# Layer-3 weight loading and first row chunks moved into the softmax phase; weight split done in place and spread over more steps

A Trainium2 kernel in raw Bass, reviewed for correctness before it was run.

## The reference

~~~python
import numpy as np
import jax
import jax.numpy as jnp
def _softmax(x, axis=-1):
    return jax.nn.softmax(x, axis=axis)
def _gelu(x):
    return jax.nn.gelu(x, approximate=True)
def _silu(x):
    return jax.nn.silu(x)
def _sigmoid(x):
    return jax.nn.sigmoid(x)
def _layernorm(x, axis=-1, eps=1e-05):
    m = jnp.mean(x, axis=axis, keepdims=True)
    v = jnp.var(x, axis=axis, keepdims=True)
    return (x - m) / jnp.sqrt(v + eps)
def _scatter_add(tgt, idx, src, axis=0):
    return tgt.at[idx].add(src)
def _segment_sum(src, seg, n):
    return jax.ops.segment_sum(src, seg, n)
kernel_name = 'mk_gnn_resnorm_d4_gnn_r8_c5eed4'
def setup_inputs(seed: int=0):
    np.random.seed(seed)
    _w = jnp.asarray
    def _rec_inputs():
        import jax
        import jax.numpy as jnp
        _gk = jax.random.key(seed)
        x = -8.776e-05 + 1 * jax.random.normal(jax.random.fold_in(_gk, 1), (6250, 256), jnp.float32)
        src = jax.random.randint(jax.random.fold_in(_gk, 2), (100000,), 0, 6250, jnp.int32)
        dst = jax.random.randint(jax.random.fold_in(_gk, 3), (100000,), 0, 6250, jnp.int32)
        _o = jnp.argsort(dst, stable=True)
        src = src[_o]
        dst = dst[_o]
        edge_attr_3 = -1.09012e-05 + 0.99985 * jax.random.normal(jax.random.fold_in(_gk, 12), (100000, 3), jnp.float32)
        edge_type_16 = jax.random.randint(jax.random.fold_in(_gk, 14), (100000,), 0, 16, jnp.int32)
        edge_type_20 = jax.random.randint(jax.random.fold_in(_gk, 15), (100000,), 0, 20, jnp.int32)
        edge_type_32 = jax.random.randint(jax.random.fold_in(_gk, 16), (100000,), 0, 32, jnp.int32)
        edge_weight1 = jax.random.uniform(jax.random.fold_in(_gk, 17), (100000, 1), jnp.float32, 0.0, 0.999998)
        return (x, src, dst, edge_attr_3, edge_type_16, edge_type_20, edge_type_32, edge_weight1)
    x, src, dst, edge_attr_3, edge_type_16, edge_type_20, edge_type_32, edge_weight1 = _rec_inputs()
    def _L0_gnn_setup():
        import jax, jax.numpy as jnp
        import numpy as np
        N_NODES = 2500
        N_EDGES = 40000
        IN_DIM = 256
        OUT_DIM = 256
        NUM_RELS = 32
        NUM_BASES = 8
        key = jax.random.key(seed)
        k1, k2, k3, k4, k5, k6, k7 = jax.random.split(key, 7)
        h = jax.random.normal(k1, (N_NODES, IN_DIM), dtype=jnp.float32)
        src = jax.random.randint(k2, (N_EDGES,), 0, N_NODES, dtype=jnp.int32)
        dst = jax.random.randint(k3, (N_EDGES,), 0, N_NODES, dtype=jnp.int32)
        rel_type = jax.random.randint(k4, (N_EDGES,), 0, NUM_RELS, dtype=jnp.int32)
        norm = jax.random.uniform(k5, (N_EDGES, 1), dtype=jnp.float32)
        scale_w = np.sqrt(2.0) * np.sqrt(6.0 / (IN_DIM + OUT_DIM))
        bases = jax.random.uniform(k6, (NUM_BASES, IN_DIM, OUT_DIM), dtype=jnp.float32, minval=-scale_w, maxval=scale_w)
        scale_c = np.sqrt(2.0) * np.sqrt(6.0 / (NUM_RELS + NUM_BASES))
        w_comp = jax.random.uniform(k7, (NUM_RELS, NUM_BASES), dtype=jnp.float32, minval=-scale_c, maxval=scale_c)
        return {'h': h, 'src': src, 'dst': dst, 'rel_type': rel_type, 'norm': norm, 'bases': bases, 'w_comp': w_comp}
    _L0_gnn_all = _L0_gnn_setup()
    _L0_gnn_in = {k: v for k, v in _L0_gnn_all.items() if k in ('bases', 'w_comp')}
    del _L0_gnn_all
    def _L1_gnn_setup():
        import jax, jax.numpy as jnp
        import numpy as np
        N_NODES = 6250
        N_EDGES = 100000
        NUM_RELS = 16
        FEAT = 256
        OUT = 256
        key = jax.random.key(seed)
        ks = jax.random.split(key, 7)
        h = jax.random.normal(ks[0], (N_NODES, FEAT), dtype=jnp.float32)
        norm = jax.random.uniform(ks[1], (N_EDGES, 1), dtype=jnp.float32)
        weight = jax.random.normal(ks[2], (NUM_RELS, FEAT, OUT), dtype=jnp.float32) * 0.05
        gate_weight = jax.random.normal(ks[3], (NUM_RELS, FEAT, 1), dtype=jnp.float32) * 0.05
        src = jax.random.randint(ks[4], (N_EDGES,), 0, N_NODES)
        dst = jax.random.randint(ks[5], (N_EDGES,), 0, N_NODES)
        rel_type = jax.random.randint(ks[6], (N_EDGES,), 0, NUM_RELS)
        return {'h': h, 'norm': norm, 'weight': weight, 'gate_weight': gate_weight, 'src': src, 'dst': dst, 'rel_type': rel_type}
    _L1_gnn_all = _L1_gnn_setup()
    _L1_gnn_in = {k: v for k, v in _L1_gnn_all.items() if k in ('weight', 'gate_weight')}
    del _L1_gnn_all
    def _L2_gnn_setup():
        import jax, jax.numpy as jnp
        import numpy as np
        N = 6250
        E = 50000
        IN = 256
        H = 8
        D = 32
        EF = 3
        key = jax.random.key(seed)
        ks = jax.random.split(key, 8)
        x = jax.random.normal(ks[0], (N, IN), dtype=jnp.float32)
        edge_index = jax.random.randint(ks[1], (2, E), 0, N, dtype=jnp.int64)
        edge_attr = jax.random.normal(ks[2], (E, EF), dtype=jnp.float32)
        W = jax.random.normal(ks[3], (H * D, IN), dtype=jnp.float32) * np.float32(np.sqrt(2.0 / (IN + H * D)))
        a_src = jax.random.normal(ks[4], (H, D), dtype=jnp.float32) * np.float32(np.sqrt(2.0 / (H + D)))
        a_dst = jax.random.normal(ks[5], (H, D), dtype=jnp.float32) * np.float32(np.sqrt(2.0 / (H + D)))
        edge_W = jax.random.normal(ks[6], (H * D, EF), dtype=jnp.float32) * np.float32(np.sqrt(2.0 / (EF + H * D)))
        edge_b = jnp.zeros((H * D,), dtype=jnp.float32)
        bias = jnp.zeros((H * D,), dtype=jnp.float32)
        return {'x': x, 'W': W, 'a_src': a_src, 'a_dst': a_dst, 'edge_W': edge_W, 'edge_b': edge_b, 'bias': bias, 'edge_attr': edge_attr, 'edge_index': edge_index}
    _L2_gnn_all = _L2_gnn_setup()
    _L2_gnn_in = {k: v for k, v in _L2_gnn_all.items() if k in ('W', 'a_src', 'a_dst', 'edge_W', 'edge_b', 'bias')}
    del _L2_gnn_all
    def _L3_gnn_setup():
        import jax, jax.numpy as jnp
        import numpy as np
        N_NODES = 1250
        N_EDGES = 40000
        NUM_RELS = 20
        IN_FEAT = 256
        OUT_FEAT = 256
        key = jax.random.key(seed)
        k1, k2, k3, k4, k5, k6 = jax.random.split(key, 6)
        h = jax.random.normal(k1, (N_NODES, IN_FEAT), dtype=jnp.float32)
        gain = float(np.sqrt(2.0))
        limit = gain * float(np.sqrt(6.0 / (IN_FEAT + OUT_FEAT)))
        weight = jax.random.uniform(k2, (NUM_RELS, IN_FEAT, OUT_FEAT), dtype=jnp.float32, minval=-limit, maxval=limit)
        norm = jax.random.uniform(k3, (N_EDGES, 1), dtype=jnp.float32)
        edge_src = jax.random.randint(k4, (N_EDGES,), 0, N_NODES, dtype=jnp.int32)
        edge_dst = jax.random.randint(k5, (N_EDGES,), 0, N_NODES, dtype=jnp.int32)
        rel_type = jax.random.randint(k6, (N_EDGES,), 0, NUM_RELS, dtype=jnp.int32)
        return {'h': h, 'weight': weight, 'norm': norm, 'edge_src': edge_src, 'edge_dst': edge_dst, 'rel_type': rel_type}
    _L3_gnn_all = _L3_gnn_setup()
    _L3_gnn_in = {k: v for k, v in _L3_gnn_all.items() if k in ('weight',)}
    del _L3_gnn_all
    return {'x': x, 'src': src, 'dst': dst, 'edge_attr_3': edge_attr_3, 'edge_type_16': edge_type_16, 'edge_type_20': edge_type_20, 'edge_type_32': edge_type_32, 'edge_weight1': edge_weight1, 'L0_gnn_bases': _L0_gnn_in['bases'], 'L0_gnn_w_comp': _L0_gnn_in['w_comp'], 'L1_gnn_weight': _L1_gnn_in['weight'], 'L1_gnn_gate_weight': _L1_gnn_in['gate_weight'], 'L2_gnn_W': _L2_gnn_in['W'], 'L2_gnn_a_src': _L2_gnn_in['a_src'], 'L2_gnn_a_dst': _L2_gnn_in['a_dst'], 'L2_gnn_edge_W': _L2_gnn_in['edge_W'], 'L2_gnn_edge_b': _L2_gnn_in['edge_b'], 'L2_gnn_bias': _L2_gnn_in['bias'], 'L3_gnn_weight': _L3_gnn_in['weight']}
def reference(x, src, dst, edge_attr_3, edge_type_16, edge_type_20, edge_type_32, edge_weight1, L0_gnn_bases, L0_gnn_w_comp, L1_gnn_weight, L1_gnn_gate_weight, L2_gnn_W, L2_gnn_a_src, L2_gnn_a_dst, L2_gnn_edge_W, L2_gnn_edge_b, L2_gnn_bias, L3_gnn_weight):
    import jax
    import jax.numpy as jnp
    def _L0_gnn_ref(h, src, dst, rel_type, norm, bases, w_comp):
        import jax, jax.numpy as jnp
        import numpy as np
        N_NODES = 2500
        N_EDGES = 40000
        IN_DIM = 256
        OUT_DIM = 256
        NUM_RELS = 32
        NUM_BASES = 8
        weight = jnp.einsum('rb,bio->rio', w_comp, bases)
        xw = jnp.einsum('ni,rio->nro', h, weight)
        msg = xw[src, rel_type] * norm
        out = jax.ops.segment_sum(msg, dst, num_segments=h.shape[0])
        return jax.nn.relu(out)
    def _L1_gnn_ref(h, norm, weight, gate_weight, src, dst, rel_type):
        import jax, jax.numpy as jnp
        import numpy as np
        N_NODES = 6250
        N_EDGES = 100000
        NUM_RELS = 16
        FEAT = 256
        OUT = 256
        n_nodes = h.shape[0]
        all_msg = jnp.einsum('nf,rfo->rno', h, weight)
        msg = all_msg[rel_type, src] * norm
        all_gate = jnp.einsum('nf,rf->rn', h, gate_weight[..., 0])
        gate = jax.nn.sigmoid(all_gate[rel_type, src])[:, None]
        msg = msg * gate
        agg = jax.ops.segment_sum(msg, dst, num_segments=n_nodes)
        return jax.nn.relu(agg)
    def _L2_gnn_ref(x, W, a_src, a_dst, edge_W, edge_b, bias, edge_attr, edge_index):
        import jax, jax.numpy as jnp
        import numpy as np
        N = 6250
        E = 50000
        IN = 256
        H = 8
        D = 32
        EF = 3
        n = x.shape[0]
        h = (x @ W.T).reshape(n, H, D)
        src, dst = (edge_index[0], edge_index[1])
        h_src = h[src]
        h_dst = h[dst]
        alpha = jnp.einsum('ehd,hd->eh', h_src, a_src) + jnp.einsum('ehd,hd->eh', h_dst, a_dst)
        enc = jax.nn.relu(edge_attr @ edge_W.T + edge_b).reshape(-1, H, D)
        alpha = alpha + jnp.sum(enc * h_dst, axis=-1)
        alpha = jnp.where(alpha >= 0, alpha, 0.2 * alpha)
        amax = jax.ops.segment_max(alpha, dst, num_segments=n)
        ex = jnp.exp(alpha - amax[dst])
        denom = jax.ops.segment_sum(ex, dst, num_segments=n)
        attn = ex / jnp.maximum(denom[dst], 1e-10)
        out = jax.ops.segment_sum(h_src * attn[..., None], dst, num_segments=n)
        return out.reshape(n, H * D) + bias
    def _L3_gnn_ref(h, weight, norm, edge_src, edge_dst, rel_type):
        import jax, jax.numpy as jnp
        import numpy as np
        N_NODES = 1250
        N_EDGES = 40000
        NUM_RELS = 20
        IN_FEAT = 256
        OUT_FEAT = 256
        h_all = jnp.einsum('ni,rio->nro', h, weight)
        msg = h_all[edge_src, rel_type] * norm
        agg = jax.ops.segment_sum(msg, edge_dst, num_segments=h.shape[0])
        return jax.nn.relu(agg)
    edge_index = jnp.stack([src, dst])
    x = _layernorm(x + _L0_gnn_ref(x, src, dst, edge_type_32, edge_weight1, L0_gnn_bases, L0_gnn_w_comp), axis=-1)
    x = _layernorm(x + _L1_gnn_ref(x, edge_weight1, L1_gnn_weight, L1_gnn_gate_weight, src, dst, edge_type_16), axis=-1)
    x = _layernorm(x + _L2_gnn_ref(x, L2_gnn_W, L2_gnn_a_src, L2_gnn_a_dst, L2_gnn_edge_W, L2_gnn_edge_b, L2_gnn_bias, edge_attr_3, edge_index), axis=-1)
    x = _layernorm(x + _L3_gnn_ref(x, L3_gnn_weight, edge_weight1, src, dst, edge_type_20), axis=-1)
    return x
_drawn_inputs = setup_inputs
def setup_inputs(seed=0):
    import zlib
    import numpy as np
    out = dict(_drawn_inputs(seed))
    spreads = {'L2_gnn_edge_b': (0.0, 0.1), 'L2_gnn_bias': (0.0, 0.1)}
    factors = {}
    for name, (base, spread) in spreads.items():
        noise = np.random.default_rng([zlib.crc32(name.encode()), seed]).standard_normal(out[name].shape)
        drawn = base * np.exp(spread * noise) if base else spread * noise
        out[name] = jnp.asarray(drawn.astype(out[name].dtype))
    for name, factor in factors.items():
        out[name] = (out[name] * factor).astype(out[name].dtype)
    return out
~~~

## The kernel before

This version passed the check below.

Parts that the change does not touch are left out, as marked.

~~~python
from contextlib import ExitStack
import concourse.bass as bass
from concourse import mybir
F32 = mybir.dt.float32
F32R = mybir.dt.float32r
I32 = mybir.dt.int32
U8 = mybir.dt.uint8
BF16 = mybir.dt.bfloat16
ALU = mybir.AluOpType
ACT = mybir.ActivationFunctionType
AX = mybir.AxisListType
P = 128
D = 256
HEADS, HD = 8, 32
HROW = HEADS * (HD + 1)
GROW = HEADS + D
W2C = D + 2 * HEADS
BASES = 8
R0, R1, R3 = 32, 16, 20
BIG = 1.0e30
EPS = 1e-5
G = 8
U = 2 * G
RH = 4
RU = RH * G
FIELDS = 9
DST, SRC, T32, T16, T20, NORM, ATTR = range(7)
def build(nc, x, edges, dst_last, bases, w_compT, w1, gate1T, w2, w2T, a_src, a_dst, edge_wT,
          edge_b, bias2, w3, ident_one, out, stop=None):
    N = out.shape[0]
    NWIN = x.shape[0] // P
    NW1 = -(-N // P)
    TILES = edges.shape[0]
    STEPS = TILES + NW1 - 1
    SLOT = -(-STEPS // NW1)
    KP = -(-STEPS // RU) * RU
    KC = -(-KP // P)
    ITERS = KP // U
    RITERS = KP // RU
    QS = P // HEADS
    QM = KP // QS
    NSC = KP * HEADS
    BLK = 4
    EDGES = NW1 - 1
    PAIRS = 2 * EDGES
    INNER = TILES - EDGES
    LEAD = 2 * EDGES
    TURN = -(-(TILES - LEAD) // NW1)
    COL = PAIRS - EDGES
# ... lines 50 to 52 left out
    table = nc.dram_tensor("table", (NW1 * P, R0 * D), F32).ap()
    attr_dram = nc.dram_tensor("attr_dram", (KC * P, 9, P), BF16).ap()
    place_dram = nc.dram_tensor("place_dram", (KP // G + 1, G * P), BF16).ap()
    rows_dram = nc.dram_tensor("rows_dram", (KP // G, P, G * GROW), F32).ap()
    ex_dram = nc.dram_tensor("ex_dram", (P, QM // BLK, QS, BLK * HEADS), F32).ap()
    x3_dram = nc.dram_tensor("x3_dram", (NW1 * P, D), F32).ap()
    table3 = nc.dram_tensor("table3", (NW1 * P, R3 * D), F32).ap()
    gat_table = nc.dram_tensor("gat_table", (NW1 * P, GROW), F32).ap()
    table1 = nc.dram_tensor("table1", (NW1 * P, R1 * D), F32).ap()
    step_src = nc.dram_tensor("step_src", (P, KP), F32).ap()
    step_dst = nc.dram_tensor("step_dst", (P, KP), F32).ap()
    walk_dst = nc.dram_tensor("walk_dst", (P, KP), F32).ap()
    x1_dram = nc.dram_tensor("x1_dram", (NW1 * P, D), F32).ap()
    x2_dram = nc.dram_tensor("x2_dram", (NW1 * P, D), F32).ap()
    with ExitStack() as ctx:
        def sb(name, shape, dt=F32):
            return ctx.enter_context(nc.sbuf_tensor(name, shape, dt))
        def sb_both(name, shape):
            with nc.sbuf_tensor(name, shape, F32) as plain:
                pass
            return plain, sb(name + "_r", shape, F32R)
        def sem(name):
            return ctx.enter_context(nc.semaphore(name))
        XF = sb("X", [P, max(NWIN * D, NW1 * GROW)])
        X = XF[:, 0:NWIN * D].rearrange("p (w c) -> p w c", c=D)
# ... lines 78 to 100 left out
        S = sb("S", [P, G, HEADS])
# ... lines 102 to 107 left out
        ps = ctx.enter_context(nc.psum_tensor("ps", [P, 8, 512], F32))
        WF = 2 * R1 * D
# ... lines 110 to 114 left out
        BW = BASES * D
        OS = 8
        CC = R0 * OS
        OQ = D // (4 * OS)
        NSB = NWIN // 2
# ... lines 120 to 125 left out
        SLOTS = 9
# ... lines 127 to 146 left out
        CH = 4
        CHUNKS = KP // CH
        WS = 2 * R3 * D
        S_BANKS = R3 * D // 512
# ... lines 151 to 153 left out
        s_iota = ps[:, 7, 0:P]
        SBANKS = 3
        HALVES = -(-STEPS // 2)
        HW_ = 2 * GROW
        s_row_high = [t.rearrange("p (s c) -> p s c", c=GROW) for t in (
            A_r[:, 2 * NSC + 16 - HW_:2 * NSC + 16], work_r[:, 1152:1152 + HW_], srcf_r[:, 0:HW_], type_words_r[:, 0:HW_])]
        s_row_low = [ring_r[:, m * 2:m * 2 + 2, :] for m in range(U // 2)]
        s_xt_high_of, s_xt_low_of = (work_r[:, at:at + 512].rearrange("p (u c n) -> p u c n", u=2, c=2) for at in (128, 640))
        s_ex = work[:, 0:4 * CH * HEADS].rearrange("p (c k h) -> p c k h", c=4, h=HEADS)
        s_high = W_r[:, 0:WS].rearrange("p (c n) -> p c n", c=2)
        s_low = A_r[:, 0:WS].rearrange("p (c n) -> p c n", c=2)
        s_unit = [A[:, WS:WS + WS // 4], W[:, WS:WS + WS // 4]]
        s_raw = [u[:, 0:1024].rearrange("p (c n) -> p c n", c=2) for u in s_unit]
        assert WS + WS // 4 <= 2 * NSC + 16 - HW_ and HW_ <= 3 * KP // 4 and 4 * CH * HEADS <= 128
        assert KP % CH == 0 and BLK == CH and WS + WS // 4 <= 2 * NSC and S_BANKS % 2 == 0
        NR = U
        SB = 3
        last_acc = A[:, 0:NWIN * D].rearrange("p (w c) -> p w c", c=D)
        last_marks = W[:, 0:G * P].rearrange("p (s e) -> p s e", e=P)
        ROWS = N - (NW1 - 1) * P
        f_ring = ring[:, 0:NR, 0:D]
        f_halves = W_r[:, WF:WF + 6 * 2 * D].rearrange("p (s t c) -> p s t c", t=2, c=D)
        NH = 6
        f_marks = W[:, WF + 6 * 2 * D:WF + 6 * 2 * D + G * P].rearrange("p (s e) -> p s e", e=P)
        f_high = W_r[:, 0:WF].rearrange("p (c n) -> p c n", c=2)
# ... lines 179 to 191 left out
        F_LOWS = [(0, 1), (0, 3), (0, 6), (0, 9), (0, 12), (1, 4), (1, 8), (1, 10)]
        F_TICKS = (1, 2, 4, 6, 8, 9, 11, 13)
        assert TURN == 14
        BANK_TICKS = [1 + b * 15 // (R3 * D // 512) for b in range(R3 * D // 512)]
# ... lines 196 to 260 left out
        L_TURNS = [(k, w, q) for k in range(NSB) for w in range(blocks_of(k)) for q in range(OQ)]
        L_AT = {turn: t for t, turn in enumerate(L_TURNS)}
        L_BASES = {L_AT[k, 0, 0] + 8 + 2 * q: ((k + 1, q), (k + 1, q + 1)) for k in range(NSB - 1) for q in range(0, OQ, 2)}
        C0 = 5
        U_EARLY = [24, 42, 45, 48, 53, 57]
        U_ITEMS = (U_EARLY + [t for c in range(KC) for t in (16 * (C0 + c) + 9, 16 * (C0 + c) + 14)] +
# ... lines 267 to 273 left out
        W_STEPS = [step for g in range(TILES) for step in ([("pair", g)] if g < PAIRS else []) + ([("inner", g - EDGES)] if g >= EDGES else [])]
        W_AT = {step: n for n, step in enumerate(W_STEPS)}
        W_TICK = [[W_AT[step] for step in (("pair", g), ("inner", g - EDGES)) if step in W_AT] for g in range(TILES)]
# ... lines 277 to 308 left out
            sem("a_" + n) for n in ("targets", "ones", "encps", "relu", "hd", "prod", "red", "alpha"))
        a_attr = [sem(f"a_attr{h}") for h in range(2)]
        a_spill = [sem(f"a_spill{h}") for h in range(RH)]
        m_copied, m_turned, m_evac, m_below, m_exp, m_back, m_out, m_cols, m_row, m_kept = (sem("m_" + n) for n in (
            "copied", "turned", "evac", "below", "exp", "back", "out", "cols", "row", "kept"))
        QB = QM // BLK
        s_row = [sem(f"s_row{c}") for c in range(U // CH)]
        s_ex_in = [sem(f"s_ex_in{c}") for c in range(4)]
        s_exp, s_weighed, s_marked, s_done, s_added, s_ln = (sem("s_" + n) for n in ("exp", "weighed", "marked", "done", "added", "ln"))
        s_split_high, s_split_low = (sem("s_split_" + n) for n in ("high", "low"))
        s_w_high, s_w_low, s_xt_high, s_xt_ready, s_bank_full, s_bank_free = (
            sem("s_" + n) for n in ("w_high", "w_low", "xt_high", "xt_ready", "bank_full", "bank_free"))
        s_raw_in, s_unit_free = ([sem(f"s_{n}{u}") for u in range(2)] for n in ("raw_in", "unit_free"))
        PHASES = ([("layer0", None)] + [("fused", walk0), ("gat", walk1)] +
                  [("scores", None), ("softmax", None),
                   ("sum", None), ("last", walk3)])
        if stop is not None:
            PHASES = PHASES[:stop]
        def run(eng, parts):
            for n, (name, what) in enumerate(PHASES):
                if name in parts:
                    parts[name](what)
                eng.drain().then_inc(bar, 1)
                eng.wait_ge(bar, 5 * (n + 1))
        head_count = [0]
# ... lines 334 to 341 left out
        def _(sp):
# ... lines 343 to 345 left out
            def layer0_transfers(_):
                rows = table.rearrange("(w p) (t c) -> w t p c", p=P, t=2)
                x_rows = x.rearrange("(k w p) c -> k p w c", p=P, w=2)
                def load_x(k):
                    if k >= 2:
                        sp.wait_ge(l_turned, k - 1)
# ... lines 352 to 406 left out
            def fused_transfers(_):
# ... lines 408 to 411 left out
                def place_of(k):
# ... lines 413 to 415 left out
                    at[k] = reg
                def load_x(k):
                    place_of(k)
                    sp.dma_start(f_xin[:, k % 2, :], x_rows[bass.ds(at[k], 1)].squeeze(0)).then_inc(f_x_in[k % 2], 16)
# ... lines 420 to 449 left out
            def gat_transfers(wk):
                x1_rows = x1_dram.rearrange("(w p) c -> w p c", p=P)
                x2_rows = x2_dram.rearrange("(w p) c -> w p c", p=P)
                at = {}
                def load_x(k):
                    _, (reg,) = nc.values_load_multi_w_load_instructions(
                        order[0:1, k:k + 1], engines=[sp.engine], min_val=0, max_val=NW1 - 1,
# ... lines 457 to 463 left out
                for k in range(NW1):
# ... lines 465 to 471 left out
                    sp.wait_ge(g_row, k + 1)
                    sp.dma_start(gat_rows[bass.ds(at[k], 1)].squeeze(0), gat_stage[:, k % 2, 0:GROW]).then_inc(g_stored[k % 2], 16)
                for u in range(2):
                    sp.wait_ge(g_stored[u], 16 * ((NW1 + 1 - u) // 2))
# ... lines 476 to 483 left out
                                     attr_dram[bass.ds(i * RU + h * G, G)].rearrange("k c e -> c k e")).then_inc(a_attr[h % 2], 16)
                    sp.dma_start(place[:, h % 2, :], place_dram[bass.ds(i * RH + h, 1)].squeeze(0).partition_broadcast(P)).then_inc(a_attr[h % 2], 16)
                attributes(0, 0)
                with sp.Fori(0, RITERS) as i:
                    for h in range(RH):
                        sp.wait_ge(a_hd, i * (2 * G) + ((h + 1) * G // 2 + G // 2))
                        attributes(i, h + 1)
                        sp.wait_ge(got_half[h], i * (16 * G) + 16 * G)
                        sp.dma_start(rows_dram[bass.ds(i * RH + h, 1)].squeeze(0).rearrange("p (s c) -> p s c", c=GROW),
                                     score_rows[h]).then_inc(a_spill[h], 16)
                for h in range(RH):
                    sp.wait_ge(a_spill[h], 16 * RITERS + 16)
            def keep_ex(_):
                for i in range(QB):
                    sp.wait_ge(m_out, i + 1)
                    sp.dma_start(ex_dram[:, i].rearrange("p q c -> p (q c)"), W[:, NSC + i * 512:NSC + (i + 1) * 512]).then_inc(m_kept, 16)
                sp.wait_ge(m_kept, 16 * QB)
            def sum_transfers(_):
                tab = table3.rearrange("(w p) c -> w p c", p=P)
                x2_rows = x2_dram.rearrange("(w p) c -> w p c", p=P)
                x3_rows = x3_dram.rearrange("(w p) c -> w p c", p=P)
                at = {}
                def load_x(k):
                    _, (reg,) = nc.values_load_multi_w_load_instructions(
                        order[0:1, k:k + 1], engines=[sp.engine], min_val=0, max_val=NW1 - 1,
                        skip_runtime_bounds_check_because="the order is a permutation of the windows")
                    at[k] = reg
                    g = 2 * NW1 + k
                    sp.dma_start(f_xin[:, g % 2, :], x2_rows[bass.ds(at[k], 1)].squeeze(0)).then_inc(f_x_in[g % 2], 16)
                def load_rows(c):
                    if c >= 4:
                        sp.wait_ge(s_done, CH * (c - 3))
                        sp.wait_ge(s_exp, c - 3)
                        sp.wait_ge(s_weighed, c - 3)
                    sp.dma_start(s_ex[:, c % 4], ex_dram[:, c % QB, c // QB, :].rearrange("p (k h) -> p k h", h=HEADS)
                                 ).then_inc(s_ex_in[c % 4], 16)
                    half = c % 2 * CH * GROW
                    sp.dma_start(s_rows[c % 4], rows_dram[c // 2, :, half:half + CH * GROW].rearrange("p (s c) -> p s c", c=GROW)
                                 ).then_inc(s_row[c % 4], 16)
                def store_unit(q, v):
                    sp.wait_ge(s_bank_free, S_BANKS * q + S_BANKS // 2 * (v + 1))
                    sp.dma_start(tab[bass.ds(at[q], 1), :, v * WS // 4:(v + 1) * WS // 4].squeeze(0), s_unit[v]).then_inc(s_unit_free[v], 16)
                for c in range(4):
                    load_rows(c)
                for b in range(S_BANKS):
                    if b >= 2:
                        sp.wait_ge(s_w_low, b - 1)
                    for c in range(2):
                        sp.dma_start(s_raw[b % 2][:, c, :].rearrange("p (r o) -> p r o", o=D),
                                     w3[2 * b:2 * b + 2, c * P:(c + 1) * P, :].rearrange("r p o -> p r o")).then_inc(s_raw_in[b % 2], 16)
                    if b == 1:
                        load_x(0)
                        load_x(1)
                    if b in (2, 3, 5, 8):
                        load_rows(4 + (2, 3, 5, 8).index(b))
                for k in range(NW1 + 2):
                    p, q = k - 1, k - 2
                    for j in range(SLOT):
                        s = k * SLOT + j
                        c = s // CH + 3
                        if s % CH == 0 and 8 <= c < CHUNKS:
                            load_rows(c)
                        if j == 10 and 0 <= p < NW1:
                            g = 2 * NW1 + p
                            sp.wait_ge(f_normed, g + 1)
                            sp.dma_start(x3_rows[bass.ds(at[p], 1)].squeeze(0), f_xs[:, g % 2, :]).then_inc(f_x_out[g % 2], 16)
                            if p + 2 < NW1:
                                load_x(p + 2)
                        if j == 11 and q >= 0:
                            store_unit(q, 0)
                        if j == 2 and q >= 1:
                            store_unit(q - 1, 1)
                store_unit(NW1 - 1, 1)
# ... lines 557 to 559 left out
                for u in range(2):
                    sp.wait_ge(s_unit_free[u], 16 * NW1)
                    sp.wait_ge(f_x_out[u], 16 * ((3 * NW1 + 1 - u) // 2))
            def last_stores(wk):
                x3_rows = x3_dram.rearrange("(w p) c -> w p c", p=P)
                full = out[0:(NW1 - 1) * P, :].rearrange("(w p) c -> p w c", p=P)
                at = {}
                def load_x(k):
                    _, (reg,) = nc.values_load_multi_w_load_instructions(
                        order[0:1, k:k + 1], engines=[sp.engine], min_val=0, max_val=NW1 - 1,
# ... lines 570 to 585 left out
        def _(pool):
# ... lines 587 to 635 left out
            def weigh(_):
                def weighed(c):
                    rows_ = s_rows[c % 4][:, :, HEADS:GROW].rearrange("p k (h d) -> p k h d", d=HD)
                    pool.wait_ge(s_row[c % 4], 16 * (c // 4 + 1))
                    pool.wait_ge(s_ex_in[c % 4], 16 * (c // 4 + 1))
                    pool.tensor_tensor(rows_, rows_, s_ex[:, c % 4].unsqueeze(3).to_broadcast([P, CH, HEADS, HD]), ALU.mult).then_inc(s_weighed, 1)
                def low(m):
                    pool.wait_ge(s_split_high, m + 1)
                    pool.tensor_tensor(s_row_low[m % 8], ring[:, m % 8 * 2:m % 8 * 2 + 2, :], s_row_high[m % 4].bitcast(F32),
                                       ALU.subtract).then_inc(s_split_low, 1)
                weighed(0)
                for c in range(CHUNKS):
# ... lines 648 to 654 left out
        def _(dve):
# ... lines 656 to 845 left out
            def layer0(_):
# ... lines 847 to 852 left out
                dve.wait_ge(c_high, 1)
                dve.tensor_tensor(comb_low, comb_raw, comb_high.bitcast(F32), ALU.subtract).then_inc(c_low, 1)
                n = 0
                for c in range(2):
                    for h in range(2):
                        for s in range(2):
                            n += 1
                            dve.wait_ge(b_split_high, n)
                            dve.tensor_tensor(b_low_parts[:, c, h, s], raw_turned[:, c, h, s], b_high_parts[:, c, h, s].bitcast(F32),
                                              ALU.subtract).then_inc(b_split_low, 1)
                def low_x(k):
                    if k >= 2:
                        dve.wait_ge(l_xb_full, OQ * (k - 1))
                    dve.wait_ge(x_high, k + 1)
                    dve.tensor_tensor(l_xt_low[k % 2], ps[:, 0, :].rearrange("p (c n) -> p c n", c=2), l_xt_high[k % 2].bitcast(F32),
                                      ALU.subtract).then_inc(x_low, 1)
                def low_xb(k, q):
                    m = OQ * k + q
                    dve.wait_ge(xb_high, m + 1)
                    dve.tensor_tensor(l_low[m % SLOTS], ps[:, 1 + m % 2, :].rearrange("p (h n) -> p h n", h=2), l_high[m % SLOTS].bitcast(F32),
                                      ALU.subtract).then_inc(xb_low, 1)
                def to_table(t):
                    k, w, q = L_TURNS[t]
# ... lines 876 to 917 left out
            def normalise_row(g):
# ... lines 919 to 922 left out
                dve.tensor_scalar(f_xs[:, g % 2, :], f_xin[:, g % 2, :], moments[:, g % 2, 0:1], moments[:, g % 2, 3:4],
                                  ALU.subtract, ALU.mult).then_inc(f_normed, 1)
            def fused_steps(wk, acc_, marks_, banks, rows, dst):
                def mark(n):
# ... lines 927 to 953 left out
            def fused(wk):
                ch(dve.memset(X[:, :, :], 0.0))
                def low(b):
                    bank = slice(b * 512, (b + 1) * 512)
                    dve.wait_ge(f_w_high, b + 1)
                    dve.tensor_tensor(f_low[:, :, bank], f_raw[b % 2], f_high[:, :, bank].bitcast(F32), ALU.subtract).then_inc(f_w_low, 1)
                def turned(p):
                    return ps[:, SB, 0:D].rearrange("p (c n) -> p c n", c=2)
# ... lines 962 to 966 left out
                def xt_low_part(p):
                    dve.wait_ge(f_xt_high, p + 1)
                    dve.tensor_tensor(xt_low[:, p % 2, :, :], turned(p), xt_high[:, p % 2, :, :].bitcast(F32), ALU.subtract).then_inc(f_xt_ready, 1)
                def rows(k, j):
                    p = k - 1
# ... lines 972 to 984 left out
            def gat(wk):
# ... lines 986 to 1014 left out
                dve.wait_ge(g_xt, NW1)
            def last(wk):
                dve.wait_ge(v_walk, 16)
                ch(dve.memset(A[:, 0:NWIN * D], 0.0))
                def rows(k, j):
# ... lines 1020 to 1024 left out
                    if j == 7:
                        at = register_of(order, p, NW1 - 1)
                        dve.wait_ge(f_ln, 3 * g + 3)
                        dve.tensor_scalar(last_acc[:, bass.ds(at, 1), :].squeeze(1), f_xin[:, g % 2, :], moments[:, g % 2, 0:1], moments[:, g % 2, 3:4],
                                          ALU.subtract, ALU.mult).then_inc(f_normed, 1)
                fused_steps(wk, last_acc, last_marks, SB1, rows, srcf)
                dve.wait_ge(f_normed, 4 * NW1)
# ... lines 1032 to 1045 left out
            def scores(_):
# ... lines 1047 to 1059 left out
                for i in range(QB):
                    if i >= 2:
                        dve.wait_ge(m_turned, i - 1)
                    for b in range(BLK):
                        key = key_copies[i % 2][:, b * P:(b + 1) * P].rearrange("p (q h) -> p q h", h=HEADS)
                        ins = dve.tensor_copy(key, dv[:, :, i * BLK + b:i * BLK + b + 1].to_broadcast([P, QS, HEADS]))
                    ins.then_inc(m_copied, 1)
                targets = [onehot[:, :, :].rearrange("p k e -> p (k e)"), targets1[:, :]]
                def breaks():
                    dve.wait_ge(m_evac, QB)
                    ch(dve.tensor_copy(col[:, 1:2], keyT[:, 0:1]))
                    ch(dve.tensor_copy(col[:, 2:3], keyT[:, NSC - 1:NSC]))
# ... lines 1072 to 1107 left out
            def softmax(_):
                av = A[:, 0:NSC].rearrange("p (q m h) -> p q m h", q=QS, h=HEADS)
                for i in range(QB):
                    u = i % 2
                    if i >= 2:
                        dve.wait_ge(m_turned, QB + i - 1)
                    for b in range(BLK):
                        dst = work[:, u * 512 + b * P:u * 512 + (b + 1) * P].rearrange("p (q h) -> p q h", h=HEADS)
                        ins = dve.scalar_tensor_tensor(dst, av[:, :, i * BLK + b, :], 0.2, av[:, :, i * BLK + b, :], ALU.mult, ALU.max)
                    ins.then_inc(m_copied, 1)
                dve.scalar_tensor_tensor(idx[:, 0:TILES], srcf[:, 0:TILES], float(walk3.rels), types[:, walk3.tcol, 0:TILES],
                                         ALU.mult, ALU.add).then_inc(v_idx, 1)
                dve.wait_ge(m_evac, 2 * QB)
                ch(dve.tensor_tensor_scan(prefix, penalty[:, 0:NSC], alphaT, -BIG, ALU.add, ALU.max))
                ch(dve.tensor_copy(col[:, 3:4], prefix[:, NSC - 1:NSC]))
# ... lines 1123 to 1166 left out
                def below_max(i):
                    part_ = slice(i * 512, (i + 1) * 512)
                    dve.tensor_tensor(alphaT[:, part_], alphaT[:, part_], maxT[:, part_], ALU.subtract).then_inc(m_below, 1)
                for i in range(2):
                    below_max(i)
                for i in range(QB):
                    if i + 2 < QB:
                        below_max(i + 2)
                    dve.wait_ge(m_back, i + 1)
                    dve.wait_ge(m_below, i + 1)
                    dve.tensor_copy(W[:, NSC + i * 512:NSC + (i + 1) * 512].rearrange("p (q b h) -> p b q h", q=QS, h=HEADS),
                                    ps[:, 2 + i % 2, :].rearrange("p (b q h) -> p b q h", b=BLK, h=HEADS)).then_inc(m_out, 1)
                dve.wait_ge(m_out, QB)
            def attention_sum(_):
                def mark(c):
                    dve.tensor_tensor(s_marks[:, c % 2 * CH:(c % 2 + 1) * CH, :], s_iota.unsqueeze(1).to_broadcast([P, CH, P]),
                                      dloc[:, c * CH:(c + 1) * CH].unsqueeze(2).to_broadcast([P, CH, P]), ALU.is_equal).then_inc(s_marked, 1)
                def low(b):
                    bank = slice(b * 512, (b + 1) * 512)
                    dve.wait_ge(s_w_high, b + 1)
                    dve.tensor_tensor(s_low[:, :, bank], s_raw[b % 2], s_high[:, :, bank].bitcast(F32), ALU.subtract).then_inc(s_w_low, 1)
                def residual(p, j):
                    g = 2 * NW1 + p
                    inverse = S[:, g % 2, :]
                    h = f_xin[:, g % 2, :]
                    heads_of = f_xs[:, g % 2, :].rearrange("p (h d) -> p h d", d=HD)
                    if j == 0:
                        dve.wait_ge(s_added, min(STEPS, SLOT * (p + 1)))
                        window_of[0] = register_of(order, p, NW1 - 1)
                        dve.tensor_scalar(inverse, s_acc[:, bass.ds(window_of[0], 1), 0:HEADS].squeeze(1), 1e-10, None, ALU.max).then_inc(s_ln, 1)
                    if j == 1:
                        dve.wait_ge(s_ln, 3 * p + 1)
                        dve.reciprocal(inverse, inverse).then_inc(s_ln, 1)
# ... lines 1200 to 1212 left out
                def xt_high_part(p):
                    if p >= 2:
                        dve.wait_ge(s_bank_full, S_BANKS * (p - 1))
                    dve.wait_ge(f_turned, 2 * NW1 + p + 1)
                    dve.tensor_copy(s_xt_high_of[:, p % 2, :, :], turned(p)).then_inc(s_xt_high, 1)
                def xt_low_part(p):
                    dve.wait_ge(s_xt_high, p + 1)
                    dve.tensor_tensor(s_xt_low_of[:, p % 2, :, :], turned(p), s_xt_high_of[:, p % 2, :, :].bitcast(F32), ALU.subtract).then_inc(s_xt_ready, 1)
                window_of = [None]
                ch(dve.tensor_copy(s_iota, iota[:, :]))
# ... lines 1223 to 1225 left out
                for k in range(NW1 + 1):
                    p = k - 1
                    for j in range(SLOT):
                        s = k * SLOT + j
                        if s < STEPS:
                            c = s // CH
                            if s + 1 < STEPS:
                                window_next = register_of(win, s + 1, NW1 - 1)
                            dve.wait_ge(s_done, s + 1)
                            if s:
                                dve.wait_ge(s_added, s)
                            a = s_acc[:, bass.ds(window, 1), :].squeeze(1)
                            dve.tensor_tensor(a, a, ps[:, s % SB, 0:GROW], ALU.add).then_inc(s_added, 1)
                            window = window_next
                            if s % CH == CH - 1 and c + 2 < CHUNKS:
                                mark(c + 2)
                        if k == 0 and 4 <= j < 4 + S_BANKS:
                            low(j - 4)
                        if k >= 1:
                            residual(p, j)
                            row_norm(None, 2, p, j - 2, None)
                            if j == 9:
                                normalise_row(2 * NW1 + p)
                            if j == 14:
                                xt_high_part(p)
                            if j == 15:
                                xt_low_part(p)
                dve.wait_ge(s_xt_ready, NW1)
            run(dve, {"fused": fused, "layer0": layer0, "gat": gat, "last": last,
                      "scores": scores, "softmax": softmax, "sum": attention_sum})
        @block.scalar
        def _(act):
            def layer0_copies(_):
                act.wait_ge(c_made, 1)
                act.activation(comb_high, comb_raw, ACT.Copy).then_inc(c_high, 1)
                act.wait_ge(loaded, seen[0])
                for c in range(2):
                    for h in range(2):
                        for s in range(2):
                            act.activation(b_high_parts[:, c, h, s], raw_turned[:, c, h, s], ACT.Copy).then_inc(b_split_high, 1)
                def high_x(k):
                    if k >= 2:
                        act.wait_ge(l_xb_full, OQ * (k - 1))
                    act.wait_ge(l_turned, k + 1)
                    act.activation(l_xt_high[k % 2], ps[:, 0, :].rearrange("p (c n) -> p c n", c=2), ACT.Copy).then_inc(x_high, 1)
                def high_xb(k, q):
                    m = OQ * k + q
                    if m >= SLOTS:
                        act.wait_ge(l_full, freed_by(m))
                    act.wait_ge(l_xb_full, m + 1)
                    act.activation(l_high[m % SLOTS], ps[:, 1 + m % 2, :].rearrange("p (h n) -> p h n", h=2), ACT.Copy).then_inc(xb_high, 1)
                def to_table(t):
                    k, w, q = L_TURNS[t]
                    if q == 0 and k >= 1:
                        act.wait_ge(l_t_free[w], 32 * k)
                    act.wait_ge(l_full, 2 * t + 1)
                    act.activation(table_place(t, 0), comb_bank(t, 0).rearrange("p (h r o) -> p h r o", h=2, o=OS), ACT.Copy).then_inc(l_act, 1)
                high_x(0)
                act.wait_ge(b_split_low, 8)
# ... lines 1285 to 1295 left out
            def fused_copies(wk):
                for b in range(8):
                    bank = slice(b * 512, (b + 1) * 512)
                    act.wait_ge(f_raw_in[b % 2], 32 * (b // 2 + 1))
                    act.activation(f_high[:, :, bank], f_raw[b % 2], ACT.Copy).then_inc(f_w_high, 1)
                def gates_of(q):
                    act.wait_ge(f_gate_full, q + 1)
# ... lines 1303 to 1330 left out
            def gat_copies(wk):
                for p in range(NW1):
# ... lines 1333 to 1340 left out
                    row = hbuf[:, bass.ds(at, 1), :].squeeze(1).rearrange("p (h d) -> p h d", d=HD + 1)
                    act.activation(gat_stage[:, p % 2, :], bank[:, 0:W2C], ACT.Copy).then_inc(g_row, 1)
                    act.activation(row[:, :, 0:HD], bank[:, HEADS:HEADS + D].rearrange("p (h d) -> p h d", d=HD), ACT.Copy).then_inc(g_hbuf, 1)
                    act.activation(row[:, :, HD:HD + 1], bank[:, HEADS + D:W2C].unsqueeze(2), ACT.Copy).then_inc(g_hbuf, 1)
                act.wait_ge(g_hbuf, 2 * NW1)
            def scores(_):
                for i in range(QB):
                    act.wait_ge(m_turned, i + 1)
                    act.activation(keyT[:, i * 512:(i + 1) * 512], ps[:, 6 + i % 2, :], ACT.Copy).then_inc(m_evac, 1)
                act.sem_inc(a_relu, 2)
                for h in range(RH):
# ... lines 1352 to 1358 left out
            def softmax(_):
                for i in range(QB):
                    act.wait_ge(m_turned, QB + i + 1)
                    act.activation(W[:, i * 512:(i + 1) * 512], ps[:, 2 * (i % 2), :], ACT.Copy).then_inc(m_evac, 1)
                for i in range(QB):
                    act.wait_ge(m_below, i + 1)
# ... lines 1365 to 1367 left out
            def sum_copies(_):
                def exps(c):
                    act.wait_ge(s_row[c % 4], 16 * (c // 4 + 1))
                    act.wait_ge(s_ex_in[c % 4], 16 * (c // 4 + 1))
                    act.activation(s_rows[c % 4][:, :, 0:HEADS], s_ex[:, c % 4], ACT.Copy).then_inc(s_exp, 1)
                def row_high(m):
                    act.wait_ge(s_exp, m // 2 + 1)
                    act.wait_ge(s_weighed, m // 2 + 1)
                    if m >= 4:
                        act.wait_ge(s_done, 2 * (m - 4) + 2)
                    act.activation(s_row_high[m % 4], ring[:, m % 8 * 2:m % 8 * 2 + 2, :], ACT.Copy).then_inc(s_split_high, 1)
                def high(b):
                    bank = slice(b * 512, (b + 1) * 512)
                    act.wait_ge(s_raw_in[b % 2], 32 * (b // 2 + 1))
                    act.activation(s_high[:, :, bank], s_raw[b % 2], ACT.Copy).then_inc(s_w_high, 1)
                def evacuate_bank(q, b):
                    v, n = b // (S_BANKS // 2), b % (S_BANKS // 2)
                    if n == 0 and q >= 1:
                        act.wait_ge(s_unit_free[v], 16 * q)
                    act.wait_ge(s_bank_full, S_BANKS * q + b + 1)
                    act.activation(s_unit[v][:, n * 512:(n + 1) * 512], ps[:, SB + 1 + (S_BANKS * q + b) % SBANKS, :], ACT.Copy).then_inc(s_bank_free, 1)
                for c in range(2):
                    exps(c)
                for m in range(3):
                    row_high(m)
                for k in range(NW1 + 2):
                    p, q = k - 1, k - 2
                    for j in range(SLOT):
                        s = k * SLOT + j
                        if s % CH == 1 and s // CH + 2 < CHUNKS:
                            exps(s // CH + 2)
                        if s % 2 == 1 and 3 <= s // 2 + 3 < HALVES:
                            row_high(s // 2 + 3)
                        if k == 0 and 3 <= j < 3 + S_BANKS:
                            high(j - 3)
                        if 0 <= p < NW1 and j == 7:
                            deviation(2 * NW1 + p)
                        if q >= 0:
                            for b in range(S_BANKS):
                                if j == BANK_TICKS[b] + 1:
                                    evacuate_bank(q, b)
                act.wait_ge(s_bank_free, S_BANKS * NW1)
            run(act, {"layer0": layer0_copies, "fused": fused_copies, "last": last_deviations, "gat": gat_copies,
                      "scores": scores, "softmax": softmax, "sum": sum_copies})
        @block.tensor
        def _(pe):
            def setup_item(t, n):
# ... lines 1415 to 1615 left out
            def scores(_):
                for i in range(QB):
                    pe.wait_ge(m_copied, i + 1)
                    if i >= 2:
                        pe.wait_ge(m_evac, i - 1)
                    for b in range(BLK):
                        ins = pe.transpose(ps[:, 6 + i % 2, b * P:(b + 1) * P], key_copies[i % 2][:, b * P:(b + 1) * P], ident[:, :])
                    ins.then_inc(m_turned, 1)
                pe.wait_ge(m_evac, QB)
                pe.sem_inc(a_hd, G)
                targets = [onehot, targets1[:, :].rearrange("p (k e) -> p k e", e=P)]
# ... lines 1627 to 1647 left out
            def softmax(_):
                for i in range(QB):
                    u = i % 2
                    pe.wait_ge(m_copied, QB + i + 1)
                    if i >= 2:
                        pe.wait_ge(m_evac, QB + i - 1)
                    for b in range(BLK):
                        ins = pe.transpose(ps[:, 2 * u, b * P:(b + 1) * P], work[:, u * 512 + b * P:u * 512 + (b + 1) * P], ident[:, :])
# ... lines 1656 to 1674 left out
            def sum_products(_):
# ... lines 1676 to 1705 left out
                for k in range(NW1 + 2):
                    p, q = k - 1, k - 2
                    for j in range(SLOT):
# ... lines 1709 to 1711 left out
                        if q >= 0:
                            if j == 0:
                                pe.wait_ge(s_xt_ready, q + 1)
                                pe.wait_ge(s_w_low, S_BANKS)
                            for b in range(S_BANKS):
                                if j == BANK_TICKS[b]:
# ... lines 1718 to 1722 left out
def kernel(**inputs):
# ... lines 1724 to 1727 left out
    E, N = v["dst"].shape[0], v["x"].shape[0]
# ... lines 1729 to 1747 left out
    args = {k: nc.dram_tensor("in_" + k, a.shape, mybir.dt.from_np(a.dtype), kind="ExternalInput").ap() for k, a in arrays.items()}
    out = nc.dram_tensor("out_0", (N, D), F32, kind="ExternalOutput").ap()
# ... lines 1750 to 1753 left out
~~~

## The change

The last layer's weights are fetched as a few large DMAs instead of twenty small double-buffered ones. Most of them, and the first four chunks of gathered rows, are issued during the softmax phase, when the sync queue has little to do. Raw weights land in `A[:, 0:WS]`, the memory that becomes `s_low`, so the low half is formed in place. The ten high/low splits are then spread over the first 31 aggregation steps, ahead of the first table product at step 35.

~~~diff
--- before.py
+++ after.py
@@ -162,9 +162,12 @@
         s_ex = work[:, 0:4 * CH * HEADS].rearrange("p (c k h) -> p c k h", c=4, h=HEADS)
         s_high = W_r[:, 0:WS].rearrange("p (c n) -> p c n", c=2)
         s_low = A_r[:, 0:WS].rearrange("p (c n) -> p c n", c=2)
         s_unit = [A[:, WS:WS + WS // 4], W[:, WS:WS + WS // 4]]
-        s_raw = [u[:, 0:1024].rearrange("p (c n) -> p c n", c=2) for u in s_unit]
+        s_raw = A[:, 0:WS].rearrange("p (c n) -> p c n", c=2)
+        EARLY = (NSC - WS // 2) // 512
+        W_STEP = [3 + 3 * b for b in range(S_BANKS)]
+        assert 0 < EARLY < S_BANKS and W_STEP[-1] < 2 * SLOT
         assert WS + WS // 4 <= 2 * NSC + 16 - HW_ and HW_ <= 3 * KP // 4 and 4 * CH * HEADS <= 128
         assert KP % CH == 0 and BLK == CH and WS + WS // 4 <= 2 * NSC and S_BANKS % 2 == 0
         NR = U
         SB = 3
@@ -317,9 +320,10 @@
         s_exp, s_weighed, s_marked, s_done, s_added, s_ln = (sem("s_" + n) for n in ("exp", "weighed", "marked", "done", "added", "ln"))
         s_split_high, s_split_low = (sem("s_split_" + n) for n in ("high", "low"))
         s_w_high, s_w_low, s_xt_high, s_xt_ready, s_bank_full, s_bank_free = (
             sem("s_" + n) for n in ("w_high", "w_low", "xt_high", "xt_ready", "bank_full", "bank_free"))
-        s_raw_in, s_unit_free = ([sem(f"s_{n}{u}") for u in range(2)] for n in ("raw_in", "unit_free"))
+        s_raw_early, s_raw_late = sem("s_raw_early"), sem("s_raw_late")
+        s_unit_free = [sem(f"s_unit_free{u}") for u in range(2)]
         PHASES = ([("layer0", None)] + [("fused", walk0), ("gat", walk1)] +
                   [("scores", None), ("softmax", None),
                    ("sum", None), ("last", walk3)])
         if stop is not None:
@@ -492,13 +496,27 @@
                         sp.dma_start(rows_dram[bass.ds(i * RH + h, 1)].squeeze(0).rearrange("p (s c) -> p s c", c=GROW),
                                      score_rows[h]).then_inc(a_spill[h], 16)
                 for h in range(RH):
                     sp.wait_ge(a_spill[h], 16 * RITERS + 16)
+            def load_rows_of(c):
+                half = c % 2 * CH * GROW
+                sp.dma_start(s_rows[c % 4], rows_dram[c // 2, :, half:half + CH * GROW].rearrange("p (s c) -> p s c", c=GROW)
+                             ).then_inc(s_row[c % 4], 16)
+            def load_weights(c, first, last, landed):
+                sp.dma_start(s_raw[:, c, first * 512:last * 512].rearrange("p (r o) -> p r o", o=D),
+                             w3[2 * first:2 * last, c * P:(c + 1) * P, :].rearrange("r p o -> p r o")).then_inc(landed, 16)
             def keep_ex(_):
+                for c in range(4):
+                    load_rows_of(c)
+                sp.wait_ge(m_copied, 2 * QB)
+                for b in range(0, S_BANKS, 2):
+                    load_weights(0, b, b + 2, s_raw_early)
+                load_weights(1, 0, EARLY, s_raw_early)
                 for i in range(QB):
                     sp.wait_ge(m_out, i + 1)
                     sp.dma_start(ex_dram[:, i].rearrange("p q c -> p (q c)"), W[:, NSC + i * 512:NSC + (i + 1) * 512]).then_inc(m_kept, 16)
                 sp.wait_ge(m_kept, 16 * QB)
+                sp.wait_ge(s_raw_early, 16 * (S_BANKS // 2 + 1))
             def sum_transfers(_):
                 tab = table3.rearrange("(w p) c -> w p c", p=P)
                 x2_rows = x2_dram.rearrange("(w p) c -> w p c", p=P)
                 x3_rows = x3_dram.rearrange("(w p) c -> w p c", p=P)
@@ -516,33 +534,24 @@
                         sp.wait_ge(s_exp, c - 3)
                         sp.wait_ge(s_weighed, c - 3)
                     sp.dma_start(s_ex[:, c % 4], ex_dram[:, c % QB, c // QB, :].rearrange("p (k h) -> p k h", h=HEADS)
                                  ).then_inc(s_ex_in[c % 4], 16)
-                    half = c % 2 * CH * GROW
-                    sp.dma_start(s_rows[c % 4], rows_dram[c // 2, :, half:half + CH * GROW].rearrange("p (s c) -> p s c", c=GROW)
-                                 ).then_inc(s_row[c % 4], 16)
+                    if c >= 4:
+                        load_rows_of(c)
                 def store_unit(q, v):
                     sp.wait_ge(s_bank_free, S_BANKS * q + S_BANKS // 2 * (v + 1))
                     sp.dma_start(tab[bass.ds(at[q], 1), :, v * WS // 4:(v + 1) * WS // 4].squeeze(0), s_unit[v]).then_inc(s_unit_free[v], 16)
                 for c in range(4):
                     load_rows(c)
-                for b in range(S_BANKS):
-                    if b >= 2:
-                        sp.wait_ge(s_w_low, b - 1)
-                    for c in range(2):
-                        sp.dma_start(s_raw[b % 2][:, c, :].rearrange("p (r o) -> p r o", o=D),
-                                     w3[2 * b:2 * b + 2, c * P:(c + 1) * P, :].rearrange("r p o -> p r o")).then_inc(s_raw_in[b % 2], 16)
-                    if b == 1:
-                        load_x(0)
-                        load_x(1)
-                    if b in (2, 3, 5, 8):
-                        load_rows(4 + (2, 3, 5, 8).index(b))
+                load_weights(1, EARLY, S_BANKS, s_raw_late)
+                load_x(0)
+                load_x(1)
                 for k in range(NW1 + 2):
                     p, q = k - 1, k - 2
                     for j in range(SLOT):
                         s = k * SLOT + j
                         c = s // CH + 3
-                        if s % CH == 0 and 8 <= c < CHUNKS:
+                        if s % CH == 0 and 4 <= c < CHUNKS:
                             load_rows(c)
                         if j == 10 and 0 <= p < NW1:
                             g = 2 * NW1 + p
                             sp.wait_ge(f_normed, g + 1)
@@ -1183,9 +1192,9 @@
                                       dloc[:, c * CH:(c + 1) * CH].unsqueeze(2).to_broadcast([P, CH, P]), ALU.is_equal).then_inc(s_marked, 1)
                 def low(b):
                     bank = slice(b * 512, (b + 1) * 512)
                     dve.wait_ge(s_w_high, b + 1)
-                    dve.tensor_tensor(s_low[:, :, bank], s_raw[b % 2], s_high[:, :, bank].bitcast(F32), ALU.subtract).then_inc(s_w_low, 1)
+                    dve.tensor_tensor(s_low[:, :, bank], s_raw[:, :, bank], s_high[:, :, bank].bitcast(F32), ALU.subtract).then_inc(s_w_low, 1)
                 def residual(p, j):
                     g = 2 * NW1 + p
                     inverse = S[:, g % 2, :]
                     h = f_xin[:, g % 2, :]
@@ -1238,10 +1247,10 @@
                             dve.tensor_tensor(a, a, ps[:, s % SB, 0:GROW], ALU.add).then_inc(s_added, 1)
                             window = window_next
                             if s % CH == CH - 1 and c + 2 < CHUNKS:
                                 mark(c + 2)
-                        if k == 0 and 4 <= j < 4 + S_BANKS:
-                            low(j - 4)
+                        if s in W_STEP:
+                            low(W_STEP.index(s))
                         if k >= 1:
                             residual(p, j)
                             row_norm(None, 2, p, j - 2, None)
                             if j == 9:
@@ -1377,10 +1386,11 @@
                         act.wait_ge(s_done, 2 * (m - 4) + 2)
                     act.activation(s_row_high[m % 4], ring[:, m % 8 * 2:m % 8 * 2 + 2, :], ACT.Copy).then_inc(s_split_high, 1)
                 def high(b):
                     bank = slice(b * 512, (b + 1) * 512)
-                    act.wait_ge(s_raw_in[b % 2], 32 * (b // 2 + 1))
-                    act.activation(s_high[:, :, bank], s_raw[b % 2], ACT.Copy).then_inc(s_w_high, 1)
+                    if b >= EARLY:
+                        act.wait_ge(s_raw_late, 16)
+                    act.activation(s_high[:, :, bank], s_raw[:, :, bank], ACT.Copy).then_inc(s_w_high, 1)
                 def evacuate_bank(q, b):
                     v, n = b // (S_BANKS // 2), b % (S_BANKS // 2)
                     if n == 0 and q >= 1:
                         act.wait_ge(s_unit_free[v], 16 * q)
@@ -1397,10 +1407,10 @@
                         if s % CH == 1 and s // CH + 2 < CHUNKS:
                             exps(s // CH + 2)
                         if s % 2 == 1 and 3 <= s // 2 + 3 < HALVES:
                             row_high(s // 2 + 3)
-                        if k == 0 and 3 <= j < 3 + S_BANKS:
-                            high(j - 3)
+                        if s + 1 in W_STEP:
+                            high(W_STEP.index(s + 1))
                         if 0 <= p < NW1 and j == 7:
                             deviation(2 * NW1 + p)
                         if q >= 0:
                             for b in range(S_BANKS):
~~~

## The check

The check is the build for the chip, then a run in the instruction-level simulator with its race detector on. The run must end, and the outputs must be finite and agree with the reference within bounds. The ways it can end:

A. it passes
B. a data race: two accesses to the same memory (SBUF, PSUM or DRAM) that nothing orders, a PSUM bank conflict among them
C. a semaphore race: a wait that different increments can meet, or an increment or clear that is not ordered with a wait and can change what the wait sees
D. deadlock or hang: instructions wait on each other for ever, whether the build finds the cycle, the simulator stops, or the run times out
E. NaN or inf turns up in an output or on the way
F. wrong values: finite, but they differ from the reference by more than the check allows
G. a read of memory that was never written or still holds another tile's data, or an access out of bounds
H. the build refuses the kernel: no space, an operand or instruction that the hardware rules do not allow, or a check of the builder such as low-precision accumulation
I. the chip stops the program with an error

## The review, before the run

Sizes: TILES=782, NW1=49, STEPS=830, SLOT=17, KP=832, NSC=6656, QB=13, WS=10240, S_BANKS=10. Hence EARLY=(6656-5120)//512=3 and W_STEP=3,6,…,30, so the new assert holds (30<34).

**1. Early weights against the softmax phase (least trusted).**
- The early DMAs write `A[:, 0:5120]` for c=0 and `A[:, 5120:6656]` for c=1. Together they cover exactly `A[:, 0:NSC]`, the scores viewed as `av`.
- The only visible softmax use is DVE's `scalar_tensor_tensor` reading `av`. Each group of four ends in `m_copied`.
- Scores contributes 13 increments and softmax 13, so `sp.wait_ge(m_copied, 2 * QB)` is met only after the last read.
- The homes of `prefix`, `maxT` and `penalty` are not shown. If `prefix` or `maxT` lay in `A[:, 0:NSC]`, these DMAs would race with the scans.
- Evidence against that: `alphaT` appears to be `W[:, 0:NSC]`, which ACT evacuates into. The self-wait on `m_below` before writing `W[:, NSC+…]` suggests `maxT` is there.
- EARLY stops exactly at NSC, which treats the remainder of `A` as live. It is consistent, but not closed by a visible line.

**2. Early rows.**
- `load_rows_of(0..3)` fills `s_rows`, apparently all of `ring`, after only the scores barrier.
- `rows_dram` is complete because SP waited on every `a_spill`.
- No visible softmax instruction touches `ring`. It has 16×264=4224 columns, too few for a scan buffer.
- Consumers still wait on `s_row[c % 4]` in `exps` and `weighed`.

**3. Semaphore counts.**
- `s_raw_early`: five c=0 loads plus one c=1 load give 96. The wait is 16*(5+1)=96, the total, so no partial mix can satisfy it. The phase barrier then orders ACT and DVE.
- `s_raw_late`: one DMA and one threshold, 16. `high(b)` waits from b=3, exactly the first bank whose c=1 half comes late.
- `s_row`: chunk c+4 is issued only after `s_done`, `s_exp` and `s_weighed`, so increments to one semaphore remain ordered.
- The loop condition is now `4 <= c`. Step 4 loads chunk 4 and step 816 loads chunk 207. Every chunk is loaded once.

**4. In-place split.**
- DVE's `low(b)` overwrites what ACT's `high(b)` reads, but first waits `s_w_high >= b + 1`. DVE's read of the DMA data is ordered through the same chain.
- Input and output patterns are the same elements, [128,2,512] with pitch 5120. The output is F32R, as before.
- The late load covers `A[:, 6656:10240]` after the softmax barrier.
- Units at columns 10240:12800 and `s_row_high[0]` at 12800:13328 do not overlap it.

**5. Deadlock.**
- ACT reaches `high(b)` at step 2+3b. Its earlier `row_high` waits need at most `s_done` = 2*(s//2). DVE's `low(b)` is at step 3+3b, after that count is met.
- Chunk loads need `s_done >= 4(c-3)`. `exps(4)` at step 9 therefore needs only four finished steps.
- ACT's `deviation` at step 24 precedes `high(8)` at step 26. DVE supplies its input before `normalise_row` at step 26, ahead of `low(8)` at step 27.
- `low(9)` at step 30 precedes PE's `s_w_low >= 10` at step 34.
- SP's wait on `m_copied` depends on nothing SP still owes.

**6. Shapes and values.**
- Early c=0 loads take 4 relations into 1024 columns. The c=1 pieces take 6 into 1536 and 14 into 3584. Sources are `w3[2*first:2*last]`, covering all 20 relations once per half.
- Last-dimension runs are contiguous 256 floats. The arithmetic is unchanged.
- `s_ex` loads stay behind the softmax barrier because `ex_dram` and `work` are still in use until then.

The remaining doubt is a hidden softmax buffer in `A[:, 0:NSC]` or `ring`.

A 67%, B 22%, C 2%, D 3%, E 1%, F 2%, G 1%, H 2%, I 0%.

Forecast: A.

## The result

The version passed the check. It also gave the right result on a Trainium2 chip.

## Which parts matter

Each of these was run through the same check:

- the change without its part at lines 501 to 522 (from `def sum_transfers(_):`) of the kernel before: failed with a data race ("RaceCondition: Single-core race (core 0) / WRITE(ring) without proper synchronization with prior op WRITE(ring) that updates s_row0 to 32, but this WRITE only waited on s_row0 >= 16. The prior op is SDMA packets on HWDGE queue of SP (qSPDynamicHW) engines 0,1,2,3,4,5,6,7,8,9,10,11,12,13,14,15 (#1117 on engine 0). / Prior Instruction I-2463 :  SP DMACopy out=[dt.float32@ring_set:[[4224, 128], [1, 1056]]] in=[dt.float32@rows_dram_set:[[2112, 128], [1, 1056]]] queue=qSPDynamicHW mode=Copy oob_is_err=True cce_op=AluOpType.bypass single_packet=False ant_dge_p")

## Why

The version passed, so each early transfer had a free destination and a counted completion. The riskiest places follow.

**Row chunks 0 to 3.** `keep_ex` now issues `load_rows_of(c)` during softmax. The source is complete, because SP's scores part ended with `sp.wait_ge(a_spill[h], 16 * RITERS + 16)`. In the sum phase `load_rows` loads only `s_ex` for these chunks, since the row load sits under `if c >= 4:`.

The run with a part left out decides this place. It put back the unconditional row load, so chunks 0 to 3 were loaded twice. `s_row[0]` then reaches 16 from `keep_ex` and 32 from the repeat. The consumers of chunk 0, `exps(0)` and `weighed(0)`, which also write into the rows in place, wait for `16 * (c // 4 + 1)`, which is 16. The next load into that slot, chunk 4, waits on `s_done`, `s_exp` and `s_weighed`, which follow from that 16. The detector reported a write to `ring` that "only waited on s_row0 >= 16" while the prior write "updates s_row0 to 32". The part of the message shown does not name the later write. The guard is therefore needed: one load per chunk keeps the thresholds true.

**Early weights over the scores.** With NSC = 6656 and WS = 10240, the c=0 half fills `A[:, 0:5120]`. The early part of c=1 fills columns 5120 to 6656, ending exactly at NSC. DVE reads that range as `av`. The order comes from `sp.wait_ge(m_copied, 2 * QB)`: scores adds 13 and softmax adds 13, so 26 is met only after the last visible `av` read. A wait for `QB` would already be satisfied by scores and would leave the softmax reads unordered (not run). An EARLY of 4 would reach column 7168, past NSC; what softmax keeps there is not visible (not run).

**Weight completion.** `s_raw_early` receives five c=0 loads and one c=1 load, 96 in all. SP waits for `16 * (S_BANKS // 2 + 1)`, also 96, before the phase barrier. Waiting for the whole total means that no mixture of partial completions can satisfy it, the danger the Trainium skill's DMA page describes for transfers sharing a semaphore. The late load has its own semaphore, and `high(b)` waits on it from b = 3, the first bank with a late half. No other wait names that semaphore; dropping it was not run.

**In-place split.** `s_raw` and `s_low` are the same bytes of `A`. `high(b)` reads raw and writes `W_r`. `low(b)` then waits `s_w_high >= b + 1` before overwriting raw. Banks are disjoint, and `low` reads and writes the same elements in the same pattern. The old raw slots were reused and needed SP to wait on `s_w_low`; each raw column is now loaded once.

**Spread schedule.** ACT issues `high(b)` at step 2 + 3b and DVE issues `low(b)` at step 3 + 3b, each once. The last `low` is at step 30. PE waits `s_w_low >= S_BANKS` when q = 0 and j = 0, which is step 34, so the wait comes after the work in step order. SP loads chunk 4 at step 4 and chunk 207 at step 816, with no gap or repeat.

**Not settled.** The one partial run gives evidence about the guard on row loads alone. Its left-out range starts at line 501, where the `s_raw_early` wait was inserted, so that wait seems to have been left out too; the race reported is on `ring` and says nothing about that wait. The `m_copied` wait, the EARLY bound and the `s_raw_late` wait were not removed in a run. The homes of `prefix`, `maxT` and `penalty` are not visible; the clean race-detector run is the evidence that the early transfers do not collide with them.

## On a chip

The result states that this version also gave the right result on a Trainium2 chip, so its correctness there does not rest on the simulator alone. Nothing shown gives a time, so whether the earlier transfers make the kernel faster is left open.

## The review in hindsight

The forecast was right. The step that decided it was the count on `m_copied`: "Scores contributes 13 increments and softmax 13", so the wait for 26 falls after the last visible read of `av`. The total of 96 on `s_raw_early` and the `low(9)` at step 30 before PE's wait at step 34 closed the next two doubts.

The review ranked the early weights as least trusted, while the one partial run bears on the row loads. There it checked that "Every chunk is loaded once" and that chunk c+4 follows `s_done`, `s_exp` and `s_weighed`. It did not say that the new `if c >= 4:` guard is what keeps the `s_row` thresholds valid, which is what the partial run showed. The remaining 22% for a race rested on buffers whose homes are not visible, which was a fair reserve.

## What to carry to other kernels

When a prefetch is moved into an earlier phase, check that the old load is gone for exactly those trips: a repeated load shifts every later count on its semaphore, and consumers then wait on a stale threshold, as the partial run showed. The barrier before the later phase no longer protects the destination, so where the earlier phase still uses that memory, look for a wait inside it that covers its last access there. Where several DMAs that nothing orders are in flight on one semaphore, wait for the full total, as the Trainium skill's DMA page advises against reading meaning into intermediate values.
